# A change to a kernel

A Trainium2 kernel in Tile. Each change is traced through the code before it is run; then its result is given, and at the end why.

## The inputs

From the reference program:

~~~python
kernel_name = 'mk_adaln_ffn_d1_seqx_r2_f89b1b'
~~~

The reference program's inputs, by name, type and shape:

~~~text
x: float32 [8, 1024, 512]
cond_512: float32 [8, 256]
L0_cond_weight: float32 [512, 512]
L0_cond_bias: float32 [512]
L0_cond_affine_w: float32 [512, 256]
L0_cond_affine_b: float32 [512]
L0_ffn_router_w: float32 [64, 512]
L0_ffn_e_bias: float32 [64]
L0_ffn_gate_w: float32 [64, 512, 256]
L0_ffn_up_w: float32 [64, 512, 256]
L0_ffn_down_w: float32 [64, 256, 512]
L0_ffn_sh_gate_w: float32 [512, 1024]
L0_ffn_sh_up_w: float32 [512, 1024]
L0_ffn_sh_down_w: float32 [1024, 512]
~~~

## The kernel

This version passes the check below.

~~~python
from collections import deque
from contextlib import ExitStack
import concourse.bass as bass
import concourse.tile as tile
from concourse import mybir
from concourse._compat import with_exitstack
from concourse.masks import make_identity
F32 = mybir.dt.float32
F32R = mybir.dt.float32r
BF16 = mybir.dt.bfloat16
I32 = mybir.dt.int32
AF = mybir.ActivationFunctionType
ALU = mybir.AluOpType
AX = mybir.AxisListType
SYNC = mybir.DependencyInfo(mybir.DependencyClass.Sync, mybir.DependencyReason.DATA)
P = 128
C = 512
NB8 = 8
TOK = 8192
NG = 16
E = 64
H = 256
HS = 1024
CAP = TOK
SLOTS = 6
T_ALL = 576
T_STATIC = 528
BLOCK = 8
AHEAD = 5
@with_exitstack
def kernel_body(
    ctx: ExitStack,
    tc: tile.TileContext,
    x: bass.AP,
    cond_w: bass.AP,
    weight: bass.AP,
    bias: bass.AP,
    affine_w: bass.AP,
    affine_b: bass.AP,
    router_w: bass.AP,
    e_bias: bass.AP,
    gate_w: bass.AP,
    up_w: bass.AP,
    down_w: bass.AP,
    sh_gate_w: bass.AP,
    sh_up_w: bass.AP,
    sh_down_w: bass.AP,
    out: bass.AP,
):
    nc = tc.nc
    xf = x.rearrange("b l c -> (b l) c")
    EN = mybir.EngineType
    ordered = ExitStack()
    ordered.enter_context(tc.manual_schedule(engines={EN.PE, EN.Activation, EN.DVE, EN.SP}))
    dram = ctx.enter_context(tc.tile_pool(name="dram", bufs=1, space=bass.MemoryType.DRAM))
    wd = dram.tile([E, P, 6144], F32, name="wd")
    yd = dram.tile([TOK + P, C], F32, name="yd")
    tab = dram.tile([E * CAP + P, 2], I32, name="tab")
    const = ctx.enter_context(tc.tile_pool(name="const", bufs=1))
    psum = ctx.enter_context(tc.tile_pool(name="psum", bufs=1, space=bass.MemoryType.PSUM))
    def ps_gu(name):
        return psum.tile([P, 512], F32, tag="gu", bufs=2, name=name)
    def ps_dn(name):
        return psum.tile([P, 512], F32, tag="dn", bufs=4, name=name)
    def ps_tr(name):
        return psum.tile([P, 512], F32, tag="tr", bufs=1, name=name)
    def ps_rt(name):
        return psum.tile([P, 512], F32, tag="rt", bufs=1, name=name)
    idf = const.tile([P, P], F32, name="idf")
    make_identity(nc, idf)
    ones_bf = const.tile([P, P], BF16, name="ones_bf")
    nc.gpsimd.memset(ones_bf, 1.0)
    tri_bf = const.tile([P, P], BF16, name="tri_bf")
    nc.gpsimd.affine_select(
        tri_bf, ones_bf, pattern=[[1, P]], compare_op=ALU.is_gt, fill=0.0, base=0, channel_multiplier=-1
    )
    jmask = const.tile([P, 8, 8], F32, name="jmask")
    nc.gpsimd.memset(jmask, 0.0)
    for j in range(1, 8):
        nc.gpsimd.memset(jmask[:, j, 0:j], 1.0)
    base = const.tile([P, E], F32, name="base")
    base0 = const.tile([P, E], F32, name="base0")
    ebias = const.tile([P, E], F32, name="ebias")
    vals = const.tile([P, NG * 32, 2], I32, name="vals")
    posi = const.tile([P, NG * 32], I32, name="posi")
    low = const.tile([E, E], F32, name="low")
    onesf = const.tile([E, E], F32, name="onesf")
    nc.gpsimd.memset(onesf, 1.0)
    nc.gpsimd.affine_select(
        low, onesf, pattern=[[-1, E]], compare_op=ALU.is_gt, fill=0.0, base=0, channel_multiplier=1
    )
    eid64 = const.tile([E, 1], F32, name="eid64")
    nc.gpsimd.iota(eid64, pattern=[[0, 1]], base=-64 * 64, channel_multiplier=64, allow_small_or_imprecise_dtypes=True)
    wsp = ctx.enter_context(ExitStack())
    rpool = wsp.enter_context(tc.tile_pool(name="rpool", bufs=1))
    wpool = wsp.enter_context(tc.tile_pool(name="wpool", bufs=1))
    shp = wsp.enter_context(tc.tile_pool(name="shp", bufs=1))
    apool = wsp.enter_context(tc.tile_pool(name="apool", bufs=1))
    shw = {}
    def sh_load(j):
        gu = shp.tile([P, 2, 2, 512], F32R, name=f"shgu_{j}")
        for k, w_ in ((0, sh_gate_w), (1, sh_up_w)):
            rg = wpool.tile([P, 512], F32, tag="raw", bufs=3, name=f"shrg_{j}_{k}")
            nc.sync.dma_start(
                rg.rearrange("p (c f) -> p c f", c=4), w_[:, j * P : j * P + P].rearrange("(c p) f -> p c f", p=P)
            )
            nc.scalar.copy(gu[:, k, 0], rg)
            nc.vector.tensor_tensor(gu[:, k, 1], rg, gu[:, k, 0].bitcast(F32), ALU.subtract)
        rd = wpool.tile([P, 512], F32, tag="raw", bufs=3, name=f"shrd_{j}")
        nc.sync.dma_start(rd, sh_down_w[j * P : j * P + P, :])
        dn = shp.tile([P, 2, 512], F32R, name=f"shdn_{j}")
        nc.scalar.copy(dn[:, 0], rd)
        nc.vector.tensor_tensor(dn[:, 1], rd, dn[:, 0].bitcast(F32), ALU.subtract)
        shw[j] = (gu, dn)
    wth = apool.tile([P, 4, C], F32R, name="wth")
    wtl = apool.tile([P, 4, C], F32R, name="wtl")
    st = apool.tile([P, 4, NB8], F32, name="st")
    dt_ = apool.tile([P, 4, NB8], F32, name="dt_")
    bia = apool.tile([P, 4], F32, name="bia")
    rwt = apool.tile([P, 4, E], F32, name="rwt")
    xr = {}
    def x_load(g):
        xr[g] = []
        for t in range(4):
            v = apool.tile([P, C], F32, tag="xy", bufs=4, name=f"xr_{g}_{t}")
            r = g * 512 + t * P
            nc.sync.dma_start(v, xf[r : r + P, :])
            xr[g].append(v)
    aw = []
    for q in range(2):
        a_ = apool.tile([P, 2, 256], F32, tag="xb", bufs=3, name=f"aw_{q}")
        nc.sync.dma_start(a_, affine_w[q * 256 : q * 256 + 256, :].rearrange("(q p) d -> p q d", p=P))
        aw.append(a_)
    cw = apool.tile([NB8, 256], F32, tag="sg", name="cw")
    nc.sync.dma_start(cw, cond_w)
    ab = apool.tile([P, 4], F32, name="ab")
    nc.sync.dma_start(ab, affine_b.rearrange("(q p) -> p q", p=P))
    wr = []
    for q in range(4):
        a_ = apool.tile([P, C], F32, tag="yh", bufs=4, name=f"wr_{q}")
        nc.sync.dma_start(a_, weight[q * P : q * P + P, :])
        wr.append(a_)
    x_load(0)
    nc.sync.dma_start(bia, bias.rearrange("(q p) -> p q", p=P))
    rw = apool.tile([E, C], F32, tag="hh", bufs=2, name="rw")
    nc.sync.dma_start(rw, router_w)
    nc.sync.dma_start(ebias, e_bias.rearrange("(o e) -> o e", o=1).to_broadcast((P, E)))
    awt = [apool.tile([P, C], F32, tag="xb", bufs=3, name=f"awt_{d}") for d in range(2)]
    cwt = apool.tile([P, 2, NB8], F32, name="cwt")
    for d in range(2):
        pt = ps_gu(f"pawt_{d}")
        for q in range(4):
            nc.tensor.transpose(pt[:, q * P : q * P + P], aw[q // 2][:, q % 2, d * P : d * P + P], idf)
        nc.scalar.copy(awt[d], pt)
        pc = ps_rt(f"pcwt_{d}")
        nc.tensor.transpose(pc[:, :NB8], cw[:, d * P : d * P + P], idf[:NB8, :NB8])
        nc.vector.tensor_copy(cwt[:, d, :], pc[:, :NB8])
    pst = ps_rt("pst")
    for q in range(4):
        for d in range(2):
            nc.tensor.matmul(
                pst[:, q * NB8 : q * NB8 + NB8], awt[d][:, q * P : q * P + P], cwt[:, d, :], start=d == 0, stop=d == 1
            )
    for q in range(4):
        nc.vector.tensor_scalar(
            st[:, q, :], pst[:, q * NB8 : q * NB8 + NB8], 1.0 / 16.0, ab[:, q : q + 1], ALU.mult, ALU.add
        )
    s2 = apool.tile([P, 4, NB8], F32, name="s2")
    nc.vector.tensor_tensor(s2, st, st, ALU.mult)
    wt2 = [apool.tile([P, C], F32, tag="yl", bufs=4, name=f"wt2_{cc}") for cc in range(4)]
    for cc in range(4):
        pt = ps_dn(f"pwt_{cc}")
        for q in range(4):
            nc.tensor.transpose(pt[:, q * P : q * P + P], wr[q][:, cc * P : cc * P + P], idf)
        nc.scalar.copy(wth[:, cc, :], pt)
        nc.vector.tensor_tensor(wtl[:, cc, :], pt, wth[:, cc, :].bitcast(F32), ALU.subtract)
        nc.scalar.activation(wt2[cc], pt, AF.Square)
    xh = [None] * 4
    xl = [None] * 4
    def xt(g, cc):
        b = g // 2
        pt = ps_tr(f"xt_{g}_{cc}")
        for t in range(4):
            nc.tensor.transpose(pt[:, t * P : t * P + P], xr[g][t][:, cc * P : cc * P + P], idf)
        h_ = apool.tile([P, 512], F32R, tag="xh", bufs=4, name=f"xh_{g}_{cc}")
        l_ = apool.tile([P, 512], F32R, tag="xl", bufs=4, name=f"xl_{g}_{cc}")
        s = st[:, cc, b : b + 1]
        nc.scalar.activation(h_, pt, AF.Copy, scale=s)
        nc.vector.scalar_tensor_tensor(l_, pt, s, h_.bitcast(F32), ALU.mult, ALU.subtract)
        xh[cc], xl[cc] = h_, l_
    for cc in range(4):
        xt(0, cc)
    pd = ps_rt("pd")
    for q in range(4):
        for cc in range(4):
            nc.tensor.matmul(
                pd[:, q * NB8 : q * NB8 + NB8], wt2[cc][:, q * P : q * P + P], s2[:, cc, :], start=cc == 0, stop=cc == 3
            )
    dv = apool.tile([P, 32], F32, name="dv")
    nc.vector.tensor_scalar(dv, pd[:, :32], 1e-8, None, ALU.add)
    dq = apool.tile([P, 32], F32, name="dq")
    nc.scalar.activation(dq, dv, AF.Sqrt)
    d0 = apool.tile([P, 32], F32, name="d0")
    nc.vector.reciprocal(d0, dq)
    d1 = apool.tile([P, 32], F32, name="d1")
    nc.vector.tensor_tensor(d1, d0, d0, ALU.mult)
    nc.vector.tensor_tensor(d1, d1, dv, ALU.mult)
    nc.vector.tensor_scalar(d1, d1, -0.5, 1.5, ALU.mult, ALU.add)
    nc.vector.tensor_tensor(dt_.rearrange("p q b -> p (q b)"), d0, d1, ALU.mult)
    pr = ps_rt("pr")
    for cc in range(4):
        nc.tensor.transpose(pr[:, cc * E : cc * E + E], rw[:, cc * P : cc * P + P], idf[:E, :E])
    nc.vector.tensor_copy(rwt.rearrange("p c e -> p (c e)"), pr[:, : 4 * E])
    unit_raw = {}
    def unit_load(u):
        e, k = divmod(u, 6)
        raw = wpool.tile([P, 512], F32, tag="raw", bufs=3, name=f"raw_{u}")
        if k < 4:
            nc.sync.dma_start(raw[:, 0:H], gate_w[e, k * P : k * P + P, :])
            nc.sync.dma_start(raw[:, H : 2 * H], up_w[e, k * P : k * P + P, :])
        else:
            nc.sync.dma_start(raw, down_w[e, (k - 4) * P : (k - 4) * P + P, :])
        unit_raw[u] = raw
    def unit_split(u):
        raw = unit_raw.pop(u)
        sp_ = wpool.tile([P, 2, 512], F32R, tag="split", bufs=3, name=f"split_{u}")
        nc.scalar.copy(sp_[:, 0, :], raw)
        nc.vector.tensor_tensor(sp_[:, 1, :], raw, sp_[:, 0, :].bitcast(F32), ALU.subtract)
        return sp_
    n_units = 6 * E
    ustate = {"load": 0, "split": 0, "store": None, "acc": 0.0}
    def unit_step():
        if ustate["split"] >= n_units and ustate["store"] is None:
            return
        if ustate["store"] is not None:
            u, sp_ = ustate["store"]
            e, k = divmod(u, 6)
            nc.sync.dma_start(wd[e, :, k * 1024 : k * 1024 + 1024], sp_.rearrange("p b f -> p (b f)").bitcast(F32))
            ustate["store"] = None
        if ustate["split"] < ustate["load"]:
            u = ustate["split"]
            ustate["store"] = (u, unit_split(u))
            ustate["split"] += 1
        while ustate["load"] < min(n_units, ustate["split"] + 3):
            unit_load(ustate["load"])
            ustate["load"] += 1
    routing = deque()
    rate = [0.0]
    def advance():
        if routing:
            try:
                next(routing[0])
            except StopIteration:
                routing.popleft()
    def fill(n=1):
        for _ in range(n):
            advance()
        ustate["acc"] += rate[0]
        while ustate["acc"] >= 1.0:
            ustate["acc"] -= 1.0
            unit_step()
    scatters = []
    def route(g, lg):
        sc = rpool.tile([P, 256], F32, tag="sc", name=f"sc_{g}")
        nc.scalar.activation(sc, lg[:, :256], AF.Sigmoid)
        sb = rpool.tile([P, 256], F32, tag="r1", name=f"sb_{g}")
        nc.vector.tensor_tensor(
            sb.rearrange("p (t e) -> p t e", t=4),
            sc.rearrange("p (t e) -> p t e", t=4),
            ebias.unsqueeze(1).to_broadcast((P, 4, E)),
            ALU.add,
        )
        yield
        v = sb.rearrange("p (g i) -> p g i", i=8)
        h1 = rpool.tile([P, 32, 4], F32, tag="r2", name=f"h1_{g}")
        l1 = rpool.tile([P, 32, 4], F32, tag="r3", name=f"l1_{g}")
        nc.vector.tensor_tensor(h1, v[:, :, 0:4], v[:, :, 4:8], ALU.max)
        nc.vector.tensor_tensor(l1, v[:, :, 0:4], v[:, :, 4:8], ALU.min)
        h2 = rpool.tile([P, 32, 2], F32, tag="h2", name=f"h2_{g}")
        m2 = rpool.tile([P, 32, 2], F32, tag="m2", name=f"m2_{g}")
        l2 = rpool.tile([P, 32, 2], F32, tag="l2", name=f"l2_{g}")
        nc.vector.tensor_tensor(h2, h1[:, :, 0:2], h1[:, :, 2:4], ALU.max)
        nc.vector.tensor_tensor(m2, h1[:, :, 0:2], h1[:, :, 2:4], ALU.min)
        nc.vector.tensor_tensor(l2, l1[:, :, 0:2], l1[:, :, 2:4], ALU.max)
        nc.vector.tensor_tensor(l2, l2, m2, ALU.max)
        yield
        h3 = rpool.tile([P, 32, 1], F32, tag="h3", name=f"h3_{g}")
        m3 = rpool.tile([P, 32, 1], F32, tag="m3", name=f"m3_{g}")
        l3 = rpool.tile([P, 32, 1], F32, tag="l3", name=f"l3_{g}")
        nc.vector.tensor_tensor(h3, h2[:, :, 0:1], h2[:, :, 1:2], ALU.max)
        nc.vector.tensor_tensor(m3, h2[:, :, 0:1], h2[:, :, 1:2], ALU.min)
        nc.vector.tensor_tensor(l3, l2[:, :, 0:1], l2[:, :, 1:2], ALU.max)
        nc.vector.tensor_tensor(l3, l3, m3, ALU.max)
        gs = rpool.tile([P, 4, 8], F32, tag="gs", name=f"gs_{g}")
        nc.vector.tensor_tensor(gs.rearrange("p t i -> p (t i)"), h3.rearrange("p g o -> p (g o)"), l3.rearrange("p g o -> p (g o)"), ALU.add)
        yield
        gi = gs.unsqueeze(2).to_broadcast((P, 4, 8, 8))
        gj = gs.unsqueeze(3).to_broadcast((P, 4, 8, 8))
        gt = rpool.tile([P, 4, 8, 8], F32, tag="r2", name=f"gt_{g}")
        ge = rpool.tile([P, 4, 8, 8], F32, tag="r3", name=f"ge_{g}")
        nc.vector.tensor_tensor(gt, gi, gj, ALU.is_gt)
        nc.vector.tensor_tensor(ge, gi, gj, ALU.is_ge)
        yield
        nc.vector.tensor_tensor(
            ge.rearrange("p t j i -> p t (j i)"),
            ge.rearrange("p t j i -> p t (j i)"),
            jmask.rearrange("p j i -> p (j i)").unsqueeze(1).to_broadcast((P, 4, 64)),
            ALU.mult,
        )
        nc.vector.tensor_tensor(
            gt.rearrange("p t j i -> p (t j i)"), gt.rearrange("p t j i -> p (t j i)"), ge.rearrange("p t j i -> p (t j i)"), ALU.max
        )
        yield
        cnt = rpool.tile([P, 32], F32, tag="cnt", name=f"cnt_{g}")
        nc.vector.tensor_reduce(cnt, gt.rearrange("p t j i -> p (t j) i"), AX.X, ALU.add)
        pen = rpool.tile([P, 32], F32, tag="pen", name=f"pen_{g}")
        nc.vector.tensor_scalar(pen, cnt, 3.5, -1.0e30, ALU.is_gt, ALU.mult)
        msk = rpool.tile([P, 256], F32, tag="r3", name=f"msk_{g}")
        nc.vector.tensor_tensor(
            msk.rearrange("p (g i) -> p g i", i=8), v, pen.unsqueeze(2).to_broadcast((P, 32, 8)), ALU.add
        )
        yield
        mx = rpool.tile([P, 32], F32, tag="mx", name=f"mx_{g}")
        mr = rpool.tile([P, 256], F32, tag="r2", name=f"mr_{g}")
        for t in range(4):
            nc.vector.max(mx[:, t * 8 : t * 8 + 8], msk[:, t * E : t * E + E])
            if t == 1:
                yield
        for t in range(4):
            nc.vector.match_replace(mr[:, t * E : t * E + E], mx[:, t * 8 : t * 8 + 8], msk[:, t * E : t * E + E], -3.0e38)
            if t % 2 == 1:
                yield
        sel = rpool.tile([P, 256], BF16, tag="sel", name=f"sel_{g}")
        nc.vector.tensor_tensor(sel, mr, msk, ALU.is_lt)
        yield
        yield
        rk = ps_rt(f"rk_{g}")
        for t in range(4):
            for s in range(t + 1):
                nc.tensor.matmul(
                    rk[:, t * E : t * E + E],
                    tri_bf if s == t else ones_bf,
                    sel[:, s * E : s * E + E],
                    start=s == 0,
                    stop=s == t,
                )
        for s in range(4):
            nc.tensor.matmul(rk[:, 256 : 256 + E], ones_bf, sel[:, s * E : s * E + E], start=s == 0, stop=s == 3)
        yield
        pos = rpool.tile([P, 256], F32, tag="r1", name=f"pos_{g}")
        nc.vector.tensor_tensor(
            pos.rearrange("p (t e) -> p t e", t=4),
            rk[:, :256].rearrange("p (t e) -> p t e", t=4),
            base.unsqueeze(1).to_broadcast((P, 4, E)),
            ALU.add,
        )
        nc.vector.tensor_tensor(base, rk[:, 256 : 256 + E], base, ALU.add)
        nc.vector.tensor_tensor(pos, pos, sel, ALU.mult)
        yield
        p8 = rpool.tile([P, 32], F32, tag="p8", name=f"p8_{g}")
        for t in range(4):
            nc.vector.max(p8[:, t * 8 : t * 8 + 8], pos[:, t * E : t * E + E])
            if t == 1:
                yield
        nc.vector.tensor_scalar(posi[:, g * 32 : g * 32 + 32], p8, -1.0, None, ALU.add)
        w8 = rpool.tile([P, 32], F32, tag="w8", name=f"w8_{g}")
        jk = rpool.tile([P, E], F32, tag="jk", name=f"jk_{g}")
        for t in range(4):
            for k in range(8):
                i = t * 8 + k
                nc.vector.scalar_tensor_tensor(
                    jk, pos[:, t * E : t * E + E], p8[:, i : i + 1], sc[:, t * E : t * E + E], ALU.is_equal, ALU.mult, accum_out=w8[:, i : i + 1]
                )
                if k % 4 == 3:
                    yield
        den = rpool.tile([P, 4], F32, tag="den", name=f"den_{g}")
        nc.vector.tensor_reduce(den, w8.rearrange("p (t k) -> p t k", t=4), AX.X, ALU.add)
        nc.vector.tensor_scalar(den, den, 1e-20, None, ALU.add)
        nc.vector.reciprocal(den, den)
        nc.vector.tensor_tensor(
            vals[:, g * 32 : g * 32 + 32, 1].bitcast(F32).rearrange("p (t k) -> p t k", t=4),
            w8.rearrange("p (t k) -> p t k", t=4),
            den.unsqueeze(2).to_broadcast((P, 4, 8)),
            ALU.mult,
        )
        for i in range(g * 32, g * 32 + 32):
            d = nc.gpsimd.indirect_dma_start(
                tab[:, :], bass.IndirectOffsetOnAxis(ap=posi[:, i : i + 1], axis=0), vals[:, i, :], None
            )
            if scatters:
                tc.declare_no_dep(d.ins, group="tab", reason="every position is written once")
            tc.add_to_no_dep_group("tab", d.ins)
            scatters.append(d.ins)
    def cond(g):
        yts, yhs, yls = [], [], []
        b = g // 2
        for oc in range(4):
            p_ = ps_gu(f"cond_{g}_{oc}")
            n = 0
            for a_, b_ in ((wth, xh), (wtl, xh), (wth, xl)):
                for cc in range(4):
                    nc.tensor.matmul(p_, a_[:, cc, oc * P : oc * P + P], b_[cc], start=n == 0, stop=n == 11)
                    n += 1
            yt = apool.tile([P, 512], F32, tag="xy", bufs=4, name=f"yt_{g}_{oc}")
            nc.scalar.activation(yt, p_, AF.Identity, bias=bia[:, oc : oc + 1], scale=dt_[:, oc, b : b + 1])
            nc.vector.tensor_scalar(yt, yt, 256.0, -256.0, ALU.min, ALU.max)
            yh = apool.tile([P, 512], F32R, tag="yh", bufs=4, name=f"yh_{g}_{oc}")
            yl = apool.tile([P, 512], F32R, tag="yl", bufs=4, name=f"yl_{g}_{oc}")
            nc.scalar.copy(yh, yt)
            nc.vector.tensor_tensor(yl, yt, yh.bitcast(F32), ALU.subtract)
            yts.append(yt)
            yhs.append(yh)
            yls.append(yl)
            if oc < 3:
                fill()
        return yts, yhs, yls
    def rows(g, t, yts, lg):
        pt = ps_tr(f"yr_{g}_{t}")
        for oc in range(4):
            nc.tensor.transpose(pt[:, oc * P : oc * P + P], yts[oc][:, t * P : t * P + P], idf)
        for oc in range(4):
            nc.tensor.matmul(
                lg[:, t * E : t * E + E], yts[oc][:, t * P : t * P + P], rwt[:, oc, :], start=oc == 0, stop=oc == 3
            )
        yr = apool.tile([P, 512], F32, tag="yr", bufs=2, name=f"yr_{g}_{t}")
        nc.scalar.copy(yr, pt)
        r = g * 512 + t * P
        nc.sync.dma_start(yd[r : r + P, :], yr)
    def gu_half(g, j, half, yh, yl):
        gu = shw[j][0]
        p_ = ps_gu(f"gu_{g}_{j}_{half}")
        n = 0
        for b_, m_ in ((0, yh), (1, yh), (0, yl)):
            for cc in range(4):
                nc.tensor.matmul(p_, gu[:, half, b_, cc * P : cc * P + P], m_[cc], start=n == 0, stop=n == 11)
                n += 1
        return p_
    def hidden(g, j, pg, pu):
        sg = apool.tile([P, 512], F32, tag="sg", name=f"sg_{g}_{j}")
        nc.scalar.activation(sg, pg, AF.Silu)
        nc.vector.tensor_tensor(sg, sg, pu, ALU.mult)
        hh = apool.tile([P, 512], F32R, tag="hh", bufs=2, name=f"hh_{g}_{j}")
        hl = apool.tile([P, 512], F32R, tag="hl", bufs=2, name=f"hl_{g}_{j}")
        nc.scalar.copy(hh, sg)
        nc.vector.tensor_tensor(hl, sg, hh.bitcast(F32), ALU.subtract)
        return hh, hl
    def sh_down(j, pd_, hh, hl):
        dn = shw[j][1]
        for t in range(4):
            for n, (a_, b_) in enumerate(((hh, 0), (hh, 1), (hl, 0))):
                nc.tensor.matmul(
                    pd_[t], a_[:, t * P : t * P + P], dn[:, b_, :], start=j == 0 and n == 0, stop=j == 7 and n == 2
                )
    xbs = {}
    def xb_load(g, t):
        r = g * 512 + t * P
        xb = apool.tile([P, 512], F32, tag="xb", bufs=3, name=f"xb_{g}_{t}")
        nc.sync.dma_start(xb, xf[r : r + P, :])
        xbs[g, t] = xb
    def shared_out(g, pd_):
        for t in range(4):
            r = g * 512 + t * P
            xb = xbs.pop((g, t))
            nc.vector.tensor_tensor(xb, pd_[t], xb, ALU.add)
            nc.sync.dma_start(out[r : r + P, :], xb)
            if t == 0:
                xb_load(g, 3)
    iot = apool.tile([P, E], I32, name="iot")
    nc.gpsimd.iota(iot, pattern=[[CAP, E]], base=1, channel_multiplier=0)
    nc.vector.tensor_copy(base, iot)
    nc.vector.tensor_copy(base0, iot)
    tokid = apool.tile([P, NG * 4, 8], I32, tag="hh", bufs=2, name="tokid")
    nc.gpsimd.iota(tokid, pattern=[[P, NG * 4], [0, 8]], base=0, channel_multiplier=1)
    nc.vector.tensor_copy(vals[:, :, 0], tokid.rearrange("p a k -> p (a k)"))
    zrow = apool.tile([P, C], F32, tag="sg", name="zrow")
    nc.vector.memset(zrow, 0.0)
    padrow = apool.tile([P, P, 2], I32, tag="hh", bufs=2, name="padrow")
    nc.vector.memset(padrow, 0)
    padid = apool.tile([P, P], I32, tag="hl", bufs=2, name="padid")
    nc.gpsimd.iota(padid, pattern=[[1, P]], base=TOK, channel_multiplier=0)
    nc.vector.tensor_copy(padrow[:, :, 0], padid)
    for j in range(8):
        sh_load(j)
    nc.sync.dma_start(yd[TOK : TOK + P, :], zrow)
    nc.sync.dma_start(out[TOK : TOK + P, :], zrow)
    nc.sync.dma_start(
        tab[0 : E * CAP, :].rearrange("(p a j) s -> p a (j s)", p=P, j=P),
        padrow.rearrange("p j s -> p (j s)").unsqueeze(1).to_broadcast((P, 32, 2 * P)),
    )
    nc.sync.dma_start(
        tab[E * CAP :, :].rearrange("(o j) s -> o (j s)", o=1), padrow[0:1].rearrange("p j s -> p (j s)")
    )
    ys = cond(0)
    rate[0] = 1.22
    for g in range(NG):
        yts, yhs, yls = ys
        lg = ps_rt(f"lg_{g}")
        pd_ = None
        hs = None
        for j in range(8):
            pg = gu_half(g, j, 0, yhs, yls)
            if j < 2:
                rows(g, 2 * j, yts, lg)
            fill()
            pu = gu_half(g, j, 1, yhs, yls)
            if j < 2:
                rows(g, 2 * j + 1, yts, lg)
            if j == 1:
                routing.append(route(g, lg))
                if g + 1 < NG:
                    x_load(g + 1)
            if j > 0:
                if pd_ is None:
                    pd_ = [ps_dn(f"dn_{g}_{t}") for t in range(4)]
                sh_down(j - 1, pd_, *hs)
            hs = hidden(g, j, pg, pu)
            if j == 5:
                for t in range(3):
                    xb_load(g, t)
            fill(2)
            if g + 1 < NG and 3 <= j < 7:
                xt(g + 1, j - 3)
        if g + 1 < NG:
            while routing:
                advance()
            ys = cond(g + 1)
        sh_down(7, pd_, *hs)
        shared_out(g, pd_)
    while routing:
        fill()
    while ustate["split"] < n_units or ustate["store"] is not None:
        unit_step()
    wsp.close()
    metpool = ctx.enter_context(tc.tile_pool(name="metpool", bufs=1))
    met = metpool.tile([1, 4, T_ALL], I32, name="met")
    metp = metpool.tile([1, T_ALL], I32, name="metp")
    ntot = metpool.tile([1, 1], I32, name="ntot")
    with tc.tile_pool(name="mpool", bufs=1) as mp:
        def mt(shape, name, dt=F32):
            return mp.tile(shape, dt, name=name)
        irow = mt([E, T_ALL], "irow")
        nc.gpsimd.iota(irow, pattern=[[1, T_ALL]], base=0, channel_multiplier=0, allow_small_or_imprecise_dtypes=True)
        cf = mt([P, E], "cf")
        nc.vector.tensor_tensor(cf, base, base0, ALU.subtract)
        ci = mt([P, E], "ci", I32)
        nc.vector.tensor_scalar(ci, cf, float(P - 1), None, ALU.add)
        cs = mt([P, E], "cs", I32)
        nc.vector.tensor_scalar(cs, ci, 7, None, ALU.arith_shift_right)
        nt = mt([P, E], "nt")
        nc.vector.tensor_copy(nt, cs)
        total = mt([P, 1], "total")
        nc.vector.tensor_reduce(total, nt, AX.X, ALU.add)
        nc.vector.tensor_copy(ntot, total[0:1])
        ntr = nt[0:E, :]
        pc = ps_tr("pntc")
        nc.tensor.transpose(pc[0:E, :P], nt, idf)
        ntc = mt([E, 1], "ntc")
        nc.vector.tensor_copy(ntc, pc[0:E, 0:1])
        ne = mt([E, E], "ne")
        m_ = mt([E, 1], "m_")
        nc.vector.tensor_scalar(ne, ntr, 0.5, None, ALU.is_gt)
        nc.vector.tensor_reduce(m_, ne, AX.X, ALU.add)
        c1 = mt([E, E], "c1")
        nc.vector.tensor_scalar(c1, ntr, ntc, None, ALU.is_gt)
        c2 = mt([E, E], "c2")
        nc.vector.scalar_tensor_tensor(c2, ntr, ntc, low, ALU.is_equal, ALU.mult)
        nc.vector.tensor_tensor(c1, c1, c2, ALU.add)
        rk = mt([E, 1], "rk")
        nc.vector.tensor_reduce(rk, c1, AX.X, ALU.add)
        up_ = mt([E, 1], "up_")
        nc.vector.tensor_scalar(up_, rk, 2.0, None, ALU.mult)
        dn_ = mt([E, 1], "dn_")
        nc.vector.tensor_scalar(dn_, m_, 2.0, -1.0, ALU.mult, ALU.add)
        nc.vector.tensor_tensor(dn_, dn_, up_, ALU.subtract)
        pz = mt([E, 1], "pz")
        nc.vector.tensor_tensor(pz, up_, dn_, ALU.min)
        dg = mt([E, E], "dg")
        nc.vector.tensor_scalar(dg, idf[0:E, 0:E], pz, None, ALU.mult)
        pp = ps_rt("ppos")
        nc.tensor.matmul(pp[0:E, 0:E], onesf, dg, start=True, stop=True)
        sta = mt([E, 1], "sta")
        nc.vector.scalar_tensor_tensor(c2, pp[0:E, 0:E], pz, ntr, ALU.is_lt, ALU.mult, accum_out=sta)
        end = mt([E, 1], "end")
        nc.vector.tensor_tensor(end, sta, ntc, ALU.add)
        nz = mt([E, 1], "nz")
        nc.vector.tensor_scalar(nz, ntc, 0.5, None, ALU.is_gt)
        pq = mt([E, 1], "pq", I32)
        nc.vector.tensor_scalar(pq, pz, 43.0, None, ALU.mult)
        nc.vector.tensor_scalar(pq, pq, 8, None, ALU.arith_shift_right)
        slot = mt([E, 1], "slot")
        nc.vector.scalar_tensor_tensor(slot, pq, float(-SLOTS), pz, ALU.mult, ALU.add)
        cols = mt([E, 4], "cols")
        nc.vector.tensor_tensor(cols[:, 0:1], eid64, sta, ALU.subtract)
        nc.vector.tensor_scalar(cols[:, 1:2], eid64, 1.0 / 64.0, 64.0, ALU.mult, ALU.add)
        nc.vector.tensor_copy(cols[:, 2:3], slot)
        nc.vector.memset(cols[:, 3:4], 1.0)
        ind = mt([E, T_ALL], "ind")
        nc.vector.tensor_scalar(ind, irow, sta, None, ALU.is_ge)
        nc.vector.scalar_tensor_tensor(ind, irow, end, ind, ALU.is_lt, ALU.mult)
        fst = mt([E, T_ALL], "fst")
        nc.vector.tensor_scalar(fst, irow, sta, nz, ALU.is_equal, ALU.mult)
        iv = mt([1, T_ALL], "iv")
        for a0, a1 in ((0, 512), (512, T_ALL)):
            n = a1 - a0
            pv = ps_gu(f"pv_{a0}")
            nc.tensor.matmul(pv[0:1, :n], cols[:, 3:4], ind[:, a0:a1], start=True, stop=True)
            nc.vector.tensor_tensor(iv[:, a0:a1], pv[0:1, :n], irow[0:1, a0:a1], ALU.mult)
            po_ = ps_gu(f"pof_{a0}")
            nc.tensor.matmul(po_[0:1, :n], cols[:, 0:1], ind[:, a0:a1], start=True, stop=True)
            nc.vector.tensor_tensor(iv[:, a0:a1], po_[0:1, :n], iv[:, a0:a1], ALU.add)
            nc.vector.tensor_scalar(met[:, 0, a0:a1], iv[:, a0:a1], float(E * CAP // P), float(P), ALU.add, ALU.mult)
            pe = ps_dn(f"pe_{a0}")
            nc.tensor.matmul(pe[0:1, :n], cols[:, 1:2], ind[:, a0:a1], start=True, stop=True)
            nc.scalar.copy(met[:, 1, a0:a1], pe[0:1, :n])
            pl = ps_dn(f"pl_{a0}")
            nc.tensor.matmul(pl[0:1, :n], cols[:, 2:3], ind[:, a0:a1], start=True, stop=True)
            nc.scalar.copy(met[:, 2, a0:a1], pl[0:1, :n])
            nc.vector.tensor_copy(metp[:, a0:a1], pl[0:1, :n])
            pf = ps_dn(f"pf_{a0}")
            nc.tensor.matmul(pf[0:1, :n], cols[:, 3:4], fst[:, a0:a1], start=True, stop=True)
            nc.scalar.copy(met[:, 3, a0:a1], pf[0:1, :n])
    mainp = ctx.enter_context(tc.tile_pool(name="mainp", bufs=1))
    wsl = mainp.tile([P, SLOTS, 6144], F32R, name="wsl")
    first_idx = [True]
    def routed(t0, t1, tag, relax):
        s_ = {}
        done = {}
        def wload(i):
            e = nc.sync.value_load(met[0:1, 1, i : i + 1], min_val=0, max_val=E - 1)
            s = nc.sync.value_load(met[0:1, 2, i : i + 1], min_val=0, max_val=SLOTS - 1)
            f = nc.sync.value_load(met[0:1, 3, i : i + 1], min_val=0, max_val=1)
            d = nc.sync.dma_start(
                wsl[:, bass.ds(s, 1), :].bitcast(F32), wd[bass.ds(e, 1)].rearrange("o p f -> p o f"), cond=f
            )
            s_[i]["w"] = d.ins
            if relax:
                keep = []
                if i - SLOTS >= t0:
                    tc.add_manual_dep(d.ins, done[i - SLOTS].name, SYNC, reason="slot is free")
                    keep = [done[i - SLOTS]]
                if done:
                    tc.declare_no_dep(d.ins, group=tag + "m", keep=keep, reason="another slot")
                if i > t0:
                    tc.declare_no_dep(d.ins, group=tag + "w", reason="another slot")
                tc.add_to_no_dep_group(tag + "w", d.ins)
        def gather(i):
            off = nc.sync.value_load(met[0:1, 0, i : i + 1], min_val=0, max_val=E * CAP)
            ix = mainp.tile([P, 2], I32, tag="ix", bufs=8, name=f"ix_{i}")
            d = nc.sync.dma_start(ix, tab[bass.ds(off, P), :])
            if first_idx[0]:
                first_idx[0] = False
                for sc_ in scatters:
                    tc.add_manual_dep(d.ins, sc_.name, SYNC, reason="positions are written")
            xg = mainp.tile([P, C], F32, tag="xg", bufs=AHEAD + 1, name=f"xg_{i}")
            nc.gpsimd.indirect_dma_start(xg, None, yd[:, :], bass.IndirectOffsetOnAxis(ap=ix[:, 0:1], axis=0))
            s_[i] = {"ix": ix, "xg": xg}
        def turn(i):
            xg = s_[i]["xg"]
            pt = ps_tr(f"pt_{i}")
            for c in range(4):
                nc.tensor.transpose(pt[:, c * P : c * P + P], xg[:, c * P : c * P + P], idf)
            h_ = mainp.tile([P, 512], F32R, tag="gxh", bufs=2, name=f"gxh_{i}")
            l_ = mainp.tile([P, 512], F32R, tag="gxl", bufs=2, name=f"gxl_{i}")
            nc.scalar.copy(h_, pt)
            nc.vector.tensor_tensor(l_, pt, h_.bitcast(F32), ALU.subtract)
            s_[i]["x"] = (h_, l_)
        def up(i):
            h_, l_ = s_[i]["x"]
            sl = nc.tensor.value_load(metp[0:1, i : i + 1], min_val=0, max_val=SLOTS - 1)
            s_[i]["sl"] = sl
            mms = s_[i]["mm"] = []
            p_ = ps_gu(f"pg_{i}")
            n = 0
            for a_, b_ in ((h_, 0), (h_, 1), (l_, 0)):
                for c in range(4):
                    o = c * 1024 + b_ * 512
                    mms.append(
                        nc.tensor.matmul(
                            p_,
                            a_[:, c * P : c * P + P],
                            wsl[:, bass.ds(sl, 1), o : o + 512].rearrange("p o f -> p (o f)"),
                            start=n == 0,
                            stop=n == 11,
                        ).ins
                    )
                    n += 1
            sg = mainp.tile([P, H], F32, tag="gsg", bufs=2, name=f"gsg_{i}")
            nc.scalar.activation(sg, p_[:, 0:H], AF.Silu)
            hf = mainp.tile([P, H], F32, tag="ghf", bufs=2, name=f"ghf_{i}")
            nc.vector.tensor_tensor(hf, sg, p_[:, H : 2 * H], ALU.mult)
            s_[i]["h"] = hf
        def turn_h(i):
            hf = s_[i]["h"]
            pt = ps_rt(f"ph_{i}")
            for c in range(2):
                nc.tensor.transpose(pt[:, c * P : c * P + P], hf[:, c * P : c * P + P], idf)
            h_ = mainp.tile([P, H], F32R, tag="ghh", bufs=2, name=f"ghh_{i}")
            l_ = mainp.tile([P, H], F32R, tag="ghl", bufs=2, name=f"ghl_{i}")
            nc.scalar.copy(h_, pt[:, :H])
            nc.vector.tensor_tensor(l_, pt[:, :H], h_.bitcast(F32), ALU.subtract)
            s_[i]["hs"] = (h_, l_)
        def down(i):
            h_, l_ = s_[i]["hs"]
            sl = s_[i]["sl"]
            mms = s_[i]["mm"]
            p_ = ps_dn(f"po_{i}")
            n = 0
            for a_, b_ in ((h_, 0), (h_, 1), (l_, 0)):
                for c in range(2):
                    o = 4096 + c * 1024 + b_ * 512
                    mms.append(
                        nc.tensor.matmul(
                            p_,
                            a_[:, c * P : c * P + P],
                            wsl[:, bass.ds(sl, 1), o : o + 512].rearrange("p o f -> p (o f)"),
                            start=n == 0,
                            stop=n == 5,
                        ).ins
                    )
                    n += 1
            if relax:
                for q, m in enumerate(mms):
                    tc.add_to_no_dep_group(tag + "m", m)
                    if q == 0:
                        tc.add_manual_dep(m, s_[i]["w"].name, SYNC, reason="weights")
                    tc.declare_no_dep(m, group=tag + "w", keep=[s_[i]["w"]] if q == 0 else [], reason="another slot")
                done[i] = mms[-1]
            ix = s_[i]["ix"]
            o_ = mainp.tile([P, C], F32, tag="go", bufs=3, name=f"go_{i}")
            nc.scalar.activation(o_, p_, AF.Copy, scale=ix[:, 1:2].bitcast(F32))
            nc.gpsimd.indirect_dma_start(
                out[:, :], bass.IndirectOffsetOnAxis(ap=ix[:, 0:1], axis=0), o_, None, compute_op=ALU.add
            )
        for i in range(t0 - AHEAD, t1 + 1):
            if t0 <= i + AHEAD < t1:
                gather(i + AHEAD)
            if t0 <= i + SLOTS - 2 < t1:
                wload(i + SLOTS - 2)
            if i == t0 - 1:
                turn(t0)
            if t0 <= i < t1:
                up(i)
                if i + 1 < t1:
                    turn(i + 1)
            if t0 <= i - 1:
                down(i - 1)
            if t0 <= i < t1:
                turn_h(i)
    ordered.close()
    ctx.enter_context(tc.manual_schedule())
    routed(0, T_STATIC, "r", True)
    n_tiles = nc.values_load(ntot[0:1, 0:1], min_val=0, max_val=T_ALL)
    with ExitStack() as nest:
        for t in range(T_STATIC, T_ALL, BLOCK):
            nest.enter_context(tc.If(n_tiles > t))
            routed(t, t + BLOCK, f"b{t}", False)
_INS = [
    "x",
    "cond_512",
    "L0_cond_weight",
    "L0_cond_bias",
    "L0_cond_affine_w",
    "L0_cond_affine_b",
    "L0_ffn_router_w",
    "L0_ffn_e_bias",
    "L0_ffn_gate_w",
    "L0_ffn_up_w",
    "L0_ffn_down_w",
    "L0_ffn_sh_gate_w",
    "L0_ffn_sh_up_w",
    "L0_ffn_sh_down_w",
]
def kernel(**inputs):
    import numpy as _np
    import concourse.bacc as _bacc
    import concourse.tile as _tile
    from concourse import mybir as _mybir
    from concourse.bass_utils import run_bass_kernel_spmd as _run
    nc = _bacc.Bacc("TRN2", target_bir_lowering=False, num_devices=1)
    arrays, args = {}, []
    for name in _INS:
        a = _np.ascontiguousarray(inputs[name])
        arrays[f"in_{name}_dram"] = a
        args.append(nc.dram_tensor(f"in_{name}_dram", a.shape, _mybir.dt.from_np(a.dtype), kind="ExternalInput").ap())
    args.append(nc.dram_tensor("out_0_dram", (TOK + P, C), F32, kind="ExternalOutput").ap())
    with _tile.TileContext(nc) as tc:
        kernel_body(tc, *args)
    r = _run(nc, [arrays], core_ids=[0])
    return r.results[0]["out_0_dram"][:TOK].reshape(inputs["x"].shape)
~~~

## The check

Each version is built for the chip and then run in the instruction-level simulator with its race detector on. The run must end, and the outputs must be finite and agree with the reference within bounds. A version can fail by a data race, a semaphore race, a deadlock, NaN or inf, wrong values, a read of memory that it has not written, or a refusal by the build. The simulator fills memory that was never written with NaN and refuses most reads of bytes that still belong to an earlier tile. Tile gives a tile its slot at its first write; tiles of one tag take their slots in the order in which the code first writes them, while other ready work may be reordered; a deadlock over slots is found when the kernel is built.

## Change 1, to the kernel above

~~~diff
--- before.py
+++ after.py
@@ -24,7 +24,7 @@
 CAP = TOK
 SLOTS = 6
 T_ALL = 576
-T_STATIC = 528
+T_STATIC = 529
 BLOCK = 8
 AHEAD = 5
 @with_exitstack
@@ -177,9 +177,9 @@
         nc.scalar.activation(wt2[cc], pt, AF.Square)
     xh = [None] * 4
     xl = [None] * 4
-    def xt(g, cc):
+    def xt(g, cc, bank):
         b = g // 2
-        pt = ps_tr(f"xt_{g}_{cc}")
+        pt = bank(f"xt_{g}_{cc}")
         for t in range(4):
             nc.tensor.transpose(pt[:, t * P : t * P + P], xr[g][t][:, cc * P : cc * P + P], idf)
         h_ = apool.tile([P, 512], F32R, tag="xh", bufs=4, name=f"xh_{g}_{cc}")
@@ -188,8 +188,8 @@
         nc.scalar.activation(h_, pt, AF.Copy, scale=s)
         nc.vector.scalar_tensor_tensor(l_, pt, s, h_.bitcast(F32), ALU.mult, ALU.subtract)
         xh[cc], xl[cc] = h_, l_
-    for cc in range(4):
-        xt(0, cc)
+    for cc, bank in enumerate((ps_gu, ps_gu, ps_tr, ps_rt)):
+        xt(0, cc, bank)
     pd = ps_rt("pd")
     for q in range(4):
         for cc in range(4):
@@ -252,8 +252,9 @@
                 next(routing[0])
             except StopIteration:
                 routing.popleft()
+    speed = [1]
     def fill(n=1):
-        for _ in range(n):
+        for _ in range(n * speed[0]):
             advance()
         ustate["acc"] += rate[0]
         while ustate["acc"] >= 1.0:
@@ -363,13 +364,13 @@
             if t == 1:
                 yield
         nc.vector.tensor_scalar(posi[:, g * 32 : g * 32 + 32], p8, -1.0, None, ALU.add)
+        jk = rpool.tile([P, 256], F32, tag="r2", name=f"jk_{g}")
         w8 = rpool.tile([P, 32], F32, tag="w8", name=f"w8_{g}")
-        jk = rpool.tile([P, E], F32, tag="jk", name=f"jk_{g}")
         for t in range(4):
             for k in range(8):
                 i = t * 8 + k
                 nc.vector.scalar_tensor_tensor(
-                    jk, pos[:, t * E : t * E + E], p8[:, i : i + 1], sc[:, t * E : t * E + E], ALU.is_equal, ALU.mult, accum_out=w8[:, i : i + 1]
+                    jk[:, k % 4 * E : k % 4 * E + E], pos[:, t * E : t * E + E], p8[:, i : i + 1], sc[:, t * E : t * E + E], ALU.is_equal, ALU.mult, accum_out=w8[:, i : i + 1]
                 )
                 if k % 4 == 3:
                     yield
@@ -454,7 +455,10 @@
     xbs = {}
     def xb_load(g, t):
         r = g * 512 + t * P
-        xb = apool.tile([P, 512], F32, tag="xb", bufs=3, name=f"xb_{g}_{t}")
+        if t == 0:
+            xb = apool.tile([P, 512], F32, tag="yr", bufs=2, name=f"xb_{g}_{t}")
+        else:
+            xb = apool.tile([P, 512], F32, tag="xb", bufs=3, name=f"xb_{g}_{t}")
         nc.sync.dma_start(xb, xf[r : r + P, :])
         xbs[g, t] = xb
     def shared_out(g, pd_):
@@ -463,8 +467,23 @@
             xb = xbs.pop((g, t))
             nc.vector.tensor_tensor(xb, pd_[t], xb, ALU.add)
             nc.sync.dma_start(out[r : r + P, :], xb)
-            if t == 0:
-                xb_load(g, 3)
+    def tables():
+        zrow = apool.tile([P, C], F32, tag="xh", bufs=4, name="zrow")
+        nc.vector.memset(zrow, 0.0)
+        padrow = apool.tile([P, P, 2], I32, tag="xh", bufs=4, name="padrow")
+        nc.vector.memset(padrow, 0)
+        padid = apool.tile([P, P], I32, tag="xh", bufs=4, name="padid")
+        nc.gpsimd.iota(padid, pattern=[[1, P]], base=TOK, channel_multiplier=0)
+        nc.vector.tensor_copy(padrow[:, :, 0], padid)
+        nc.sync.dma_start(yd[TOK : TOK + P, :], zrow)
+        nc.sync.dma_start(out[TOK : TOK + P, :], zrow)
+        nc.sync.dma_start(
+            tab[0 : E * CAP, :].rearrange("(p a j) s -> p a (j s)", p=P, j=P),
+            padrow.rearrange("p j s -> p (j s)").unsqueeze(1).to_broadcast((P, 32, 2 * P)),
+        )
+        nc.sync.dma_start(
+            tab[E * CAP :, :].rearrange("(o j) s -> o (j s)", o=1), padrow[0:1].rearrange("p j s -> p (j s)")
+        )
     iot = apool.tile([P, E], I32, name="iot")
     nc.gpsimd.iota(iot, pattern=[[CAP, E]], base=1, channel_multiplier=0)
     nc.vector.tensor_copy(base, iot)
@@ -472,26 +491,9 @@
     tokid = apool.tile([P, NG * 4, 8], I32, tag="hh", bufs=2, name="tokid")
     nc.gpsimd.iota(tokid, pattern=[[P, NG * 4], [0, 8]], base=0, channel_multiplier=1)
     nc.vector.tensor_copy(vals[:, :, 0], tokid.rearrange("p a k -> p (a k)"))
-    zrow = apool.tile([P, C], F32, tag="sg", name="zrow")
-    nc.vector.memset(zrow, 0.0)
-    padrow = apool.tile([P, P, 2], I32, tag="hh", bufs=2, name="padrow")
-    nc.vector.memset(padrow, 0)
-    padid = apool.tile([P, P], I32, tag="hl", bufs=2, name="padid")
-    nc.gpsimd.iota(padid, pattern=[[1, P]], base=TOK, channel_multiplier=0)
-    nc.vector.tensor_copy(padrow[:, :, 0], padid)
-    for j in range(8):
-        sh_load(j)
-    nc.sync.dma_start(yd[TOK : TOK + P, :], zrow)
-    nc.sync.dma_start(out[TOK : TOK + P, :], zrow)
-    nc.sync.dma_start(
-        tab[0 : E * CAP, :].rearrange("(p a j) s -> p a (j s)", p=P, j=P),
-        padrow.rearrange("p j s -> p (j s)").unsqueeze(1).to_broadcast((P, 32, 2 * P)),
-    )
-    nc.sync.dma_start(
-        tab[E * CAP :, :].rearrange("(o j) s -> o (j s)", o=1), padrow[0:1].rearrange("p j s -> p (j s)")
-    )
+    sh_load(0)
+    sh_load(1)
     ys = cond(0)
-    rate[0] = 1.22
     for g in range(NG):
         yts, yhs, yls = ys
         lg = ps_rt(f"lg_{g}")
@@ -507,6 +509,8 @@
                 rows(g, 2 * j + 1, yts, lg)
             if j == 1:
                 routing.append(route(g, lg))
+                if g == NG - 1:
+                    speed[0] = 3
                 if g + 1 < NG:
                     x_load(g + 1)
             if j > 0:
@@ -514,12 +518,17 @@
                     pd_ = [ps_dn(f"dn_{g}_{t}") for t in range(4)]
                 sh_down(j - 1, pd_, *hs)
             hs = hidden(g, j, pg, pu)
+            if g == 0 and j < 6:
+                sh_load(j + 2)
+            if g == 0 and j == 6:
+                tables()
+                rate[0] = 1.45
             if j == 5:
-                for t in range(3):
+                for t in range(4):
                     xb_load(g, t)
             fill(2)
             if g + 1 < NG and 3 <= j < 7:
-                xt(g + 1, j - 3)
+                xt(g + 1, j - 3, ps_tr)
         if g + 1 < NG:
             while routing:
                 advance()
@@ -753,7 +762,7 @@
     with ExitStack() as nest:
         for t in range(T_STATIC, T_ALL, BLOCK):
             nest.enter_context(tc.If(n_tiles > t))
-            routed(t, t + BLOCK, f"b{t}", False)
+            routed(t, min(t + BLOCK, T_ALL), f"b{t}", False)
 _INS = [
     "x",
     "cond_512",
~~~

### Trace

1. The diff, in order.
 - `T_STATIC = 529`: static/conditional split of `routed`; last block end clipped in the last hunk.
 - `xt(g, cc, bank)`: PSUM tag of the transposes; group 0 uses gu, gu, tr, rt, later groups tr.
 - `speed = [1]`: multiplier on `advance()` in `fill`, set to 3 in the last group.
 - `jk`: from its own [P, 64] tag to tag `r2`, [P, 256], written at quarter `k % 4`.
 - `xb_load`: t == 0 moves to tag `yr` (bufs 2); t = 1..3 stay in `xb` (bufs 3); the late load of t = 3 in `shared_out` goes away and all four load at j == 5.
 - `tables()`: `zrow`, `padrow`, `padid` move from `sg`, `hh`, `hl` to tag `xh` (bufs 4), run at g == 0, j == 6.
 - `sh_load`: 0 and 1 ahead of the loop, 2..7 inside it; `rate` becomes 1.45, set at j == 6.

2. T_STATIC. `range(529, 576, 8)` gives 529, 537, 545, 553, 561, 569. The last call is `routed(569, min(577, 576), ...)`, seven tiles, so the largest column read of `met` is 575 and `T_ALL` is 576: in bounds. Can a tile in a block need weights loaded in the static part? Yes, when an expert spans 528 and 529; `wsl` is one persistent tile, and `wload(528)` filled the slot. In the block, `relax` is False, so no dependency is dropped there. For a tile past the end, `ind` is zero, giving offset 4096 * 128 = E*CAP, the pad rows of `tab`. This closes.

3. PSUM banks of `xt(0, cc, bank)`. Are the gu and rt banks free? gu last held `pawt_0` and `pawt_1`, both read by `nc.scalar.copy(awt[d], pt)` earlier. rt last held `pst`, read by the four `tensor_scalar` calls before. The next user of rt is `pd`, whose matmuls follow xt(0,3)'s two readers, `nc.scalar.activation(h_, ...)` and `scalar_tensor_tensor`. All four transposes fill 512 columns before those reads. Each tile has one bank and Tile orders same-bank pairs. The bank choice is sound.

4. `speed`. In g = 15 the generator moves three steps per advance count. `advance` tests `if routing`, so surplus steps do nothing. `rk_15` takes rt (one buffer) only after `lg_15`; `lg_15` is last read by the sigmoid in the generator's first step. No step is skipped, since only the number per call changes. Fine.

5. `jk` in `r2` (one buffer). The order in one route is h1, gt, mr, jk. Is mr still needed when jk is first written? Its last reader is `nc.vector.tensor_tensor(sel, mr, msk, ALU.is_lt)`, many yields before. The slices are 0..63, 64..127, 128..191, 192..255; the slot already holds 256 floats for gt and mr. jk is never read, only `w8` is. The next `h1` comes in the following group's route, which starts after this one is drained by `while routing: advance()`. Closed.

6. `xb` and `yr`. At j == 5, `xb_g_0` is the fifth `yr` tile of the group: yr_g_0..3 were all written and stored at j = 0 and 1 by `rows`. So a slot comes free. `yr_{g+1}_1` may need xb_g_0's slot: its accesses, the add and `nc.sync.dma_start(out[r : r + P, :], xb)`, are in `shared_out(g)`, which precedes the `rows` calls of g + 1. In tag `xb`, three tiles per group meet three buffers, and the previous group's three are finished in `shared_out(g-1)`; in group 0 the `aw`/`awt` tiles are finished before. Closed.

7. `sh_load` inside the loop. `gu_half(0, j, ...)` reads `shw[j]`: 0 and 1 exist; `sh_load(j + 2)` at the end of trip j makes 2 at j = 0 and 7 at j = 5, so each exists before its use. Tag `raw` (3): each staging tile is consumed by copy and subtract right after its load. While `rate` is 0, no `unit_load` competes. First `unit_step` comes in the j == 6 `fill(2)`. No fault.

8. `tables()` in tag `xh`, four buffers. Users of the tag in first-write order for group 0: xh_0_0..3 before the loop, last read by `cond(0)`'s matmuls before the loop. Then `if g + 1 < NG and 3 <= j < 7: xt(g + 1, j - 3, ps_tr)` writes xh_1_0 at j = 3, xh_1_1 at j = 4, xh_1_2 at j = 5, xh_1_3 at j = 6. `tables()` sits above that line in trip j = 6, so the order continues: xh_1_0, xh_1_1, xh_1_2, zrow, padrow, padid, xh_1_3.

9. Who holds slots at that point? xh_1_0, xh_1_1 and xh_1_2 are read only by `cond(1)` (`b_[cc]` in its matmuls), which is after the loop over j. They hold three of four. One slot remains, left by group 0, and `nc.vector.memset(zrow, 0.0)` takes it.

10. padrow. `nc.vector.memset(padrow, 0)` needs a slot; could zrow's be given back? zrow is read by two SP stores printed later, but these wait only on the memset and on earlier SP work, so across engines they may go ahead, and zrow is released. padrow may then enter. So this pair alone need not lock.

11. padid. `nc.gpsimd.iota(padid, ...)` is its first write. Slots now: xh_1_0, xh_1_1, xh_1_2, padrow. padrow is released only after its two SP stores to `tab`, and these come after `nc.vector.tensor_copy(padrow[:, :, 0], padid)`, which reads padid. So padrow cannot go before padid exists, and padid cannot exist before a slot frees.

12. Can an xh_1 tile free first? Each is read by every `oc` round of `cond(1)`, whose accumulation also needs `xh[3]`, that is xh_1_3. That tile is first written after padid in the tag's order, and its ACT and DVE instructions come later on ordered queues; DVE is stopped at the `tensor_copy` of padid. Pool's freedom to reorder is no help, as the iota itself has no slot. The cycle is padid → slot → padrow's stores → tensor_copy → padid, with the other three slots held through `cond(1)` → xh_1_3 → after padid. Three short-lived tiles plus three live ones need at least five slots at once where four exist (padrow and padid live together with xh_1_0..2).

13. Would the rest of `tables()` have been in order? The route of group 0 has over twenty yields and gets 2 + 3 * 4 + 1 = 15 steps before `tables()`, so the scatters into `tab` come later than the fill. No second fault there.

14. Weighing: T_STATIC, the banks, `jk`, `xb` and `sh_load` close. The `xh` tag in `tables()` is short of one slot on every schedule, and it is met while the kernel is being built, before any simulated access. The forecast is a slot deadlock at padid in group 0, j = 6.

Verdict before the run: it deadlocks (chance of passing: 3 in 100).

### Result

The version deadlocked.

~~~text
DeadlockException: Deadlock detected!
Tile padid_966 (needed by I-967, InstIota from kernel.py::476) is waiting for a slot of tag 'xh' of pool 'apool' (bufs=4); all of that tag's slots are held by padrow_964, xh_1_0_734, xh_1_1_806, xh_1_2_904.
Tile cond_1_0_1183 (needed by I-1184, InstMatmult from kernel.py::403) is waiting for a slot of tag 'gu' of pool 'psum' (bufs=2); all of that tag's slots are held by gu_0_7_0_999, gu_0_7_1_1022.
If the tiles on a line above must be live at the same time, raise bufs= for their tag or give some of them another tag.
  line 795, in kernel: with _tile.TileContext(nc) as tc:
~~~

## Trying a fix

Step 11 found it: `padid_966` (I-967) has no `xh` slot beside `padrow_964`, `xh_1_0_734`, `xh_1_1_806` and `xh_1_2_904`. The `gu` wait of `cond_1_0_1183` on `gu_0_7_0_999` and `gu_0_7_1_1022` follows. `padid` needs a slot outside `xh`; `hl` frees one after `sh_down(5)`.

~~~diff
--- before.py
+++ after.py
@@ -473,5 +473,5 @@
         padrow = apool.tile([P, P, 2], I32, tag="xh", bufs=4, name="padrow")
         nc.vector.memset(padrow, 0)
-        padid = apool.tile([P, P], I32, tag="xh", bufs=4, name="padid")
+        padid = apool.tile([P, P], I32, tag="hl", bufs=2, name="padid")
         nc.gpsimd.iota(padid, pattern=[[1, P]], base=TOK, channel_multiplier=0)
         nc.vector.tensor_copy(padrow[:, :, 0], padid)
~~~

At j == 6 `hl_0_6` holds one buffer; `padid` takes the other and frees it at `tensor_copy`, before `hl_0_7` needs it. In `xh`, three live tiles leave one slot, passed from `zrow` to `padrow` to `xh_1_3` by SP stores that wait on nothing later. The 512-byte rows of `padid` fit, so SBUF does not grow. The main risk is a later fault hidden so far, in the conditional blocks or the shared tags; steps 2 to 7 and 13 found none. Chance of passing: 88 in 100.

The patched version passed the check.

The patched version passed: with `padid` in `hl`, the wait over slots is gone and the build ends. The run was not made on a chip. The patch cures the fault for the check. `tables()` keeps its place at `j == 6`; the price is that the `iota` of `padid` has to wait until the matmuls of `sh_down(5)` have read `hl_0_5`. Giving `padrow` the tag `hh` instead would also leave `xh` enough slots. The run proves no other hunk alone.

## Why change 1 failed

A tile keeps its slot until its last use, and tiles of one tag are first written in code order. Tiles that must live together therefore need as many slots as there are tiles. The rule on the order of first writes comes from the check's description, and the message names the tiles that hold the slots.

Before the change, `zrow`, `padrow` and `padid` used `sg`, `hh` and `hl`, ahead of the loop over groups. `padrow` and `padid` then had separate tags, and no prefetched tile of the next group held a slot of either.

On a chip. The build stops while the instructions are being ordered, so no program exists and nothing reaches a chip.

The trace in hindsight. The forecast before the first run was right, and for the real cause. Steps 8, 11 and 12 decided it: the first-write order of `xh`, then the release of `padrow` depending on `padid`. The message confirms step 10's conditional point, since `zrow` is absent from the holders.

Step 2 is false in "`wload(528)` filled the slot": the copy has `cond=f`, so it fills only where tile 528 is that expert's first tile; otherwise an earlier `wload` did. Step 9 is false in "are read only by `cond(1)`": each `xt` also reads its own tile, through `h_.bitcast(F32)` in `scalar_tensor_tensor`. The last readers are still the matmuls of `cond(1)`, so the three slots are held all the same. Step 6 places the accesses of `xb_g_0` in `shared_out(g)` and so leaves out its load, which `xb_load` issues at `j == 5`; that load too comes before the `rows` calls of g + 1, so the step's conclusion stands.

The count in step 13 holds: 15 steps come before `tables()`, and `route` has 22 yields, so the scatters follow the fill. The patched version still calls `tables()` at `j == 6`, so that count applies to it too. It also carries the other edits, and its pass supports the closings of steps 2 to 7 under the check, though it tests none of them alone.

To carry over. When scratch tiles are moved onto a rotating tag, list that tag's first writes in code order and count the tiles that must live together at each one, including prefetched tiles whose readers come after the loop. Compare the largest count with `bufs`.
